# A change to a kernel

A Trainium2 kernel in raw Bass. Each change is traced through the code before it is run; then its result is given, and at the end why.

## The inputs

From the reference program:

~~~python
kernel_name = 'mk_xattn_ffn_d4_seqx_r8_79cab8'
~~~

The reference program's inputs, by name, type and shape:

~~~text
x: float32 [2, 512, 128]
ctx_1024: float32 [2, 77, 128]
mask_Bx1x1xS2_ik0: int32 [2, 1, 1, 77]
mask_1x1xSxS2_fk0: float32 [1, 1, 512, 77]
mask_Bx1xS2_ik1: int32 [2, 1, 77]
L0_xattn_fc_w: float32 [128, 128]
L0_xattn_fc_b: float32 [128]
L0_ffn_W1: float32 [512, 128]
L0_ffn_b1: float32 [512]
L0_ffn_W2: float32 [128, 512]
L0_ffn_b2: float32 [128]
L1_xattn_Wq: float32 [128, 1024]
L1_xattn_bq: float32 [1024]
L1_xattn_Wk: float32 [128, 1024]
L1_xattn_bk: float32 [1024]
L1_xattn_Wv: float32 [128, 1024]
L1_xattn_bv: float32 [1024]
L1_xattn_Wo: float32 [1024, 128]
L1_xattn_bo: float32 [128]
L1_ffn_gate_w: float32 [512, 128]
L1_ffn_up_w: float32 [512, 128]
L1_ffn_down_w: float32 [128, 512]
L1_ffn_s_in: float32 [1]
L1_ffn_s_in_down: float32 [1]
L2_xattn_Wq: float32 [128, 128]
L2_xattn_bq: float32 [128]
L2_xattn_Wk: float32 [128, 128]
L2_xattn_bk: float32 [128]
L2_xattn_Wv: float32 [128, 128]
L2_xattn_bv: float32 [128]
L2_xattn_Wp: float32 [128, 128]
L2_xattn_bp: float32 [128]
L2_ffn_ln1_w: float32 [4, 128]
L2_ffn_ln2_w: float32 [4, 128]
L2_ffn_wq: float32 [4, 128, 1024]
L2_ffn_wk: float32 [4, 128, 256]
L2_ffn_wv: float32 [4, 128, 256]
L2_ffn_wo: float32 [4, 1024, 128]
L2_ffn_wr: float32 [4, 128, 8]
L2_ffn_wg: float32 [4, 8, 128, 256]
L2_ffn_wu: float32 [4, 8, 128, 256]
L2_ffn_wd: float32 [4, 8, 256, 128]
L3_ffn_gate_w: float32 [8, 128]
L3_ffn_w1: float32 [8, 512, 128]
L3_ffn_w2: float32 [8, 128, 512]
L3_ffn_w3: float32 [8, 512, 128]
~~~

## The kernel

This version passes the check below. Parts that the changes do not touch are left out, as marked.

~~~python
from contextlib import ExitStack
import numpy as np
import concourse.bass as bass
# ... lines 4 to 9 stand in the diff
ACT = mybir.ActivationFunctionType
AX = mybir.AxisListType
P = 128
NB, S = 2, 512
TPH = S // P
NT = NB * TPH
SC = 77
NH = 16
HK = NH * SC
NCH = -(-HK // P)
LASTCH = HK - (NCH - 1) * P
HPB = 6
L = 4
NG = 4
HD = 64
NE = 8
# ... lines 26 to 29 left out
BLOCK = 16
STOP = 8
# ... lines 32 to 48 stand in the diff
        spread = sb("spread", [SC, NH, SC])
        half_power = sb("half_power", [P, TPH])
        rope = sb("rope", [P, 4, S])
        expert_id = sb("expert_id", [P, NT, NE])
        expert_id_i = sb("expert_id_i", [P, NT, NE], I32)
# ... lines 54 to 84 left out
        xnT = sb("xnT", [P, NT * P])
# ... lines 86 to 90 left out
        keyB = sb("keyB", [P, NB, NH, SC])
        valB = sb("valB", [P, NCH, NB, P])
        probs = sb("probs", [P, 2, HK])
# ... lines 94 to 96 left out
        big = sb("big", [P, NH * 512])
        probsT = big[:, 0:NCH * 512].rearrange("p (c n) -> p c n", c=NCH)
        qbig = sb("qbig", [P, 8, NB * S])
        ohead = sb("ohead", [P, 8, S])
# ... lines 101 to 115 left out
        nvt = big[:, 0:3 * 1536].rearrange("p (i n) -> p i n", i=3)
        levels = qbig[:, 4:8, :].rearrange("p a n -> p (a n)").bitcast(BF16).rearrange("p (i n) -> p i n", n=512)
        wq_bf, wT_bf = levels[:, 0:3, :], levels[:, 3:6, :]
        xqT_bf, hq_bf, hqT_bf, xq_bf = levels[:, 6:8, :], levels[:, 8:10, :], levels[:, 10:12, :], levels[:, 12, :]
        sgate, hid = ohead[:, 0:2, :], ohead[:, 2:4, :]
# ... lines 121 to 141 stand in the diff
        top_i = sb("top_i", [P, NT, NE], U32)
        top_f = sb("top_f", [P, NT, 2])
        rt = sb("rt", [P, 4, NT])
        hot = sb("hot", [P, 4, NT, NE])
        hbits = sb("hbits", [P, NT, NE])
        hbits2 = sb("hbits2", [P, 2, NT, NE])
        comb = sb("comb", [P, NE, NT])
        ld_x, ld_c, ld_0, ld_f, ld_1, ld_n, ld_2, ld_3 = (
            sem(n) for n in ("ld_x", "ld_ctx", "ld_l0", "ld_ffn0", "ld_l1", "ld_nvfp4", "ld_l2", "ld_misc"))
        consts_pool = sem("consts_pool")
        consts_dve = sem("consts_dve")
        link_d, link_p, sq_summed = sem("link_dve"), sem("link_pool"), sem("squares_summed")
        ln_stats, ln_rstd, xn_ready = sem("ln_stats"), sem("ln_rstd"), sem("xn_ready")
        tp_full, xnT_ready = sem("tp_full"), sem("xnT_ready")
        biased, x_updated = sem("biased"), sem("x_updated")
        y_full = sem("block_out_full")
        prep_full, prep_free = sem("prep_full"), sem("prep_free")
        s_full, s_free, sub_done, exp_done = sem("scores_full"), sem("scores_free"), sem("shifted"), sem("exp_done")
        rec_done, pn_done, tr_full, pT_ready = sem("rec_done"), sem("probs_normed"), sem("probsT_full"), sem("probsT_ready")
        av_full, oT_ready = sem("av_full"), sem("oT_ready")
        q_full, q_ready = sem("q_full"), sem("q_ready")
        h_full, h_ready = sem("h_full"), sem("h_ready")
        w_sums, gamma_full, gamma_ready = sem("weight_sums"), sem("gamma_full"), sem("gamma_ready")
        keys_cleared = sem("keys_cleared")
        tr1_full, pT1_ready, av1_full, oT1_ready = (sem(n) for n in ("probs1T_full", "probs1T_ready", "values1_full", "out1_ready"))
        wmax_ready, gmax_ready, wq_ready, wT_full, wT_ready = (sem(n) for n in ("wmax_ready", "gmax_ready", "wq_ready", "wT_full", "wT_ready"))
        xq_ready, xqT_full, xqT_ready = sem("xq_ready"), sem("xqT_full"), sem("xqT_ready")
        gu_full, silu_done, hid_done, hq_ready, hqT_full, hqT_ready = (sem(n) for n in ("gate_up_full", "silu_done", "hid_done", "hq_ready", "hqT_full", "hqT_ready"))
        ld_aw, ld_wo = sem("ld_attn_w"), sem("ld_wo")
        ld_mw = [sem(f"ld_expert_w_slot{k}") for k in range(2)]
# ... lines 172 to 180 stand in the diff
        sc3_full, sc3_shift, exp3, pn3, tr3, pT3_ready = (sem(n) for n in ("sc3_full", "sc3_shift", "exp3", "pn3", "tr3_full", "pT3_ready"))
        stored = sem("stored")
# ... lines 183 to 191 left out
        def tok(n):
            return slice(n * P, (n + 1) * P)
        def three_banks(n_banks):
# ... lines 195 to 200 stand in the diff
            sp.dma_start(x[:, :, :], a["x"].rearrange("b (t p) d -> p (b t) d", p=P)).then_inc(ld_x, 16)
            sp.dma_start(ctxT[:, :, :], a["ctxT"]).then_inc(ld_c, 16)
# ... lines 203 to 221 left out
            sp.dma_start(rope[:, :, :], a["rope"]).then_inc(ld_3, 16)
            sp.dma_start(ln_w[:, :, :], a["ln_w"]).then_inc(ld_3, 16)
            sp.dma_start(router[:, :, :], a["router"]).then_inc(ld_3, 16)
            sp.dma_start(router3[:, :], a["router3"]).then_inc(ld_3, 16)
            sp.dma_start(mask3_i[:, :, :], a["mask3"].partition_broadcast(P)).then_inc(ld_3, 16)
# ... lines 227 to 248 stand in the diff
            sp.wait_ge(stored, 16)
        @block.gpsimd
        def _(pool):
            link = Link(pool, link_p)
            link(pool.memset(ident[:, :], 0.0))
# ... lines 254 to 259 stand in the diff
                                    fill=0.0, base=0, pattern=[[-8, NH]], channel_multiplier=1))
            link(pool.affine_select(out=head_of_feature[:, :], in_=head_of_feature[:, :], compare_op=ALU.is_ge,
# ... lines 262 to 268 left out
            link(pool.memset(causal_bf[:, :], 0.0))
            pool.affine_select(out=causal_bf[:, :], in_=causal_bf[:, :], compare_op=ALU.is_ge, fill=-1e9,
# ... lines 271 to 278 stand in the diff
                cols = slice(TPH * h, TPH * (h + 1))
                link(pool.tensor_scalar(var_eps[:, cols], mean_var[:, cols, 1], EPS, None, ALU.add))
                pool.tensor_tensor(rstd[:, cols], var_eps[:, cols], half_power[:, :], ALU.pow).then_inc(ln_rstd, 1)
            def add_bias(k, n, h):
# ... lines 283 to 286 left out
                pool.tensor_tensor(half(xb, h), half(x, h),
                                   bias_row[:, n, :].unsqueeze(1).broadcast_to([P, TPH, P]),
                                   ALU.add).then_inc(biased, 1)
            def norm_probs(u):
                pool.wait_ge(rec_done, u + 1)
                pr = probs[:, u % 2, :].rearrange("p (h k) -> p h k", k=SC)
                pool.tensor_tensor(pr, pr, rowrec[:, u % 2, :].unsqueeze(2).broadcast_to([P, NH, SC]),
                                   ALU.mult).then_inc(pn_done, 1)
# ... lines 295 to 303 left out
            if STOP > 1:
                for h in range(NB):
                    add_bias(2 + h, 1, h)
                    if STOP > 2:
                        if h == 0:
                            pool.wait_ge(s_full, NT)
                            pool.memset(keyB[:, :, :, :], 0.0).then_inc(keys_cleared, 1)
# ... lines 311 to 318 left out
            if STOP > 3:
                pool.wait_ge(wmax_ready, 1)
                pool.partition_all_reduce(gmax[:, :], wmax[:, :], P, bass.bass_isa.ReduceOp.max).then_inc(gmax_ready, 1)
# ... lines 322 to 335 left out
            def gather_experts(m, base):
                for k in range(2):
                    for h in range(NB):
                        pool.wait_ge(m["weighted"], (base + k) * 2 + h + 1)
# ... lines 340 to 362 stand in the diff
                        gather_experts(moe2, l * NE + ee * 2)
            if STOP > 6:
                for h in range(NB):
                    rsqrt(13 + h, h, link)
            if STOP > 7:
                for h in range(NB):
                    rsqrt(15 + h, h, link)
                with pool.Fori(0, NE // 2) as ee:
                    gather_experts(moe3, ee * 2)
        @block.tensor
        def _(pe):
# ... lines 374 to 380 left out
            def spread_values(src, n):
                flat = spread[:, :, :].rearrange("k h j -> k (h j)")
                for c in range(NCH):
                    rows = P if c < NCH - 1 else LASTCH
# ... lines 385 to 396 left out
            def turn_probs(u, n):
# ... lines 398 to 400 left out
                for c in range(NCH):
                    rows = P if c < NCH - 1 else LASTCH
# ... lines 403 to 405 left out
            def attend(h, u0, n0, k, w):
# ... lines 407 to 414 left out
                for c in range(NCH):
                    rows = P if c < NCH - 1 else LASTCH
# ... lines 417 to 606 left out
            def rms_features(n, h):
                pe.wait_ge(rms_xn, n + 1)
                if h == 1:
                    pe.wait_ge(rms_xT, n)
# ... lines 611 to 617 left out
            def experts(m, ld, pair, nc_, cols, hbuf):
                F = nc_ * P
                for k in range(2):
                    w = stream[:, k * cols:(k + 1) * cols]
                    ex = pair * 2 + k
                    pe.wait_ge(ld[k], pair * 16 + 16)
                    for h in range(NB):
                        for c in range(nc_):
                            i = nc_ * h + c
                            if i >= 2:
                                pe.wait_ge(m["h_mul"], ex * (2 * nc_) + i - 1)
                            pe.matmul(bank[i % 2], w[:, c * P:(c + 1) * P], xnT[:, h * S:(h + 1) * S],
                                      start=True, stop=True)
                            pe.matmul(bank[3 + i % 2], w[:, F + c * P:F + (c + 1) * P], xnT[:, h * S:(h + 1) * S],
                                      start=True, stop=True).then_inc(m["up_full"], 1)
                    for h in range(NB):
                        pe.wait_ge(m["h_mul"], ex * (2 * nc_) + nc_ * (h + 1))
                        for t in range(TPH):
                            for c in range(nc_):
                                mm = pe.matmul(bank[5 + h][:, tok(t)], hbuf[:, h, c, tok(t)],
# ... lines 638 to 704 stand in the diff
                    for h in range(NB):
                        for t in range(TPH):
                            for j in range(8):
                                mm = pe.matmul(bank[h][:, tok(t)], oT2[:, j, h * S + t * P:h * S + (t + 1) * P],
                                               wo_sb[:, j, :], start=(j == 0), stop=(j == 7))
                        mm.then_inc(ao_full, 1)
                    for h in range(NB):
                        rms_features(l * 4 + 2 + h, h)
                    pe.wait_ge(rms_xT, l * 4 + 4)
# ... lines 714 to 743 left out
        def _(act):
            def features_out(k, h):
                act.wait_ge(tp_full, k)
                nc.scalar.copy(xnT[:, h * S:(h + 1) * S], bank[7]).then_inc(xnT_ready, 1)
# ... lines 748 to 770 left out
            if STOP > 1:
                act.wait_ge(ld_f, 48)
                for h in range(NB):
                    features_out(3 + h, h)
                    for c in range(4):
                        act.wait_ge(h_full, 4 * h + c + 1)
                        nc.scalar.activation(dense_h[:, h, c, :], bank[c], ACT.Relu,
                                             bias=b1c[:, c:c + 1]).then_inc(h_ready, 1)
            if STOP > 2:
# ... lines 780 to 782 left out
                def query_out(h, j, b):
                    act.wait_ge(q_full, 8 * h + j + 1)
                    nc.scalar.activation(qbig[:, j, h * S:(h + 1) * S], bank[b], ACT.Identity,
                                         bias=l1bqk[:, 0, j:j + 1]).then_inc(q_ready, 1)
                for j in range(8):
                    query_out(0, j, 3 + j % 4)
                for h in range(NB):
# ... lines 790 to 802 left out
                    for j in range(8):
                        act.wait_ge(av1_full, 8 * h + j + 1)
                        nc.scalar.copy(ohead[:, j, :], bank[5 + j % 2]).then_inc(oT1_ready, 1)
            if STOP > 3:
                for m in range(3):
                    act.wait_ge(wT_full, m + 1)
                    nc.scalar.copy(wT_bf[:, m, :], bank[m].bitcast(BF16)[:, 0:512]).then_inc(wT_ready, 1)
                def input_out(h):
                    act.wait_ge(xqT_full, h + 1)
                    nc.scalar.copy(xqT_bf[:, h, :], bank[7].bitcast(BF16)[:, 0:512]).then_inc(xqT_ready, 1)
                input_out(0)
                for n in range(NT + 1):
# ... lines 815 to 822 left out
                    if n >= 1:
                        act.wait_ge(hqT_full, n)
                        nc.scalar.copy(hqT_bf[:, (n - 1) % 2, :], bank[4].bitcast(BF16)[:, 0:512]).then_inc(hqT_ready, 1)
            if STOP > 4:
                for h in range(NB):
                    features_out(7 + h, h)
                for h in range(NB):
                    act.wait_ge(q_full, 17 + h)
                    nc.scalar.activation(qbig[:, 0, h * S:(h + 1) * S], bank[h], ACT.Identity,
                                         bias=l2bqk[:, 0:1]).then_inc(q_ready, 1)
                for h in range(NB):
                    attend(h, 2 * NT + TPH * h, NT + TPH * h, 8.0 ** -0.5)
            def rms_out(l, which, h):
                n = l * 4 + 2 * which + h
                act.wait_ge(rms_tp, n + 1)
                nc.scalar.activation(xnT[:, h * S:(h + 1) * S], bank[7], ACT.Copy,
                                     scale=ln_now[:, which:which + 1]).then_inc(rms_xT, 1)
            def experts(m, base, nc_):
                for k in range(2):
                    for i in range(2 * nc_):
                        n = (base + k) * (2 * nc_) + i
                        act.wait_ge(m["up_full"], n + 1)
# ... lines 845 to 879 stand in the diff
                    nc.scalar.activation(rt[:, 1, :], rt[:, 0, :], ACT.Exp).then_inc(top_exp, 1)
                    with act.Fori(0, NE // 2) as ee:
                        experts(moe2, l * NE + ee * 2, 2)
            if STOP > 6:
                for h in range(NB):
                    features_out(9 + h, h)
                for h in range(NB):
                    act.wait_ge(sc3_shift, h + 1)
                    nc.scalar.activation(probs[:, h, 0:TPH * SC], probs[:, h, 0:TPH * SC], ACT.Exp).then_inc(exp3, 1)
                for h in range(NB):
                    act.wait_ge(tr3, h + 1)
                    nc.scalar.copy(probs1T[:, h, :], bank[3 + h][0:SC, :]).then_inc(pT3_ready, 1)
            if STOP > 7:
                for h in range(NB):
                    features_out(11 + h, h)
                act.wait_ge(top_gap, L + 1)
                nc.scalar.activation(hot[:, 0:2, :, :], hot[:, 0:2, :, :], ACT.Exp).then_inc(top_exp, 1)
# ... lines 897 to 899 left out
        def _(dve):
# ... lines 901 to 915 left out
            def place_values(n):
                for c in range(NCH):
                    rows = P if c < NCH - 1 else LASTCH
# ... lines 919 to 1036 left out
            if STOP > 2:
# ... lines 1038 to 1040 left out
                for n in range(12):
                    dve.wait_ge(prep_full, P1 + n + 1)
                    if n < 8:
                        for e in range(2):
                            rows = slice(64 * e, 64 * e + 64)
# ... lines 1046 to 1137 left out
            def rms_half(n, h):
                for t in range(TPH * h, TPH * (h + 1)):
                    ins = nc.vector.scalar_tensor_tensor(xn[:, t, :], y[:, t, :], 1.0, y[:, t, :], ALU.mult, ALU.mult,
                                                         accum_out=sq_sum[:, t:t + 1])
# ... lines 1142 to 1144 left out
                nc.vector.tensor_scalar(var_eps[:, cols], sq_sum[:, cols], 1.0 / P, EPS, ALU.mult,
                                        ALU.add).then_inc(sq_ready, 1)
# ... lines 1147 to 1150 left out
            def add_clipped(n, h, src):
                nc.vector.tensor_tensor(half(y, h), half(y, h), src, ALU.add).then_inc(y_sum, 1)
# ... lines 1153 to 1158 left out
            def top_two(link, gap_sem=None):
# ... lines 1160 to 1165 left out
                if gap_sem is not None:
# ... lines 1167 to 1171 left out
            def blend(w1, w2, link):
                link(nc.vector.tensor_tensor(hot[:, 2, :, :], hot[:, 2, :, :], w1.unsqueeze(2).broadcast_to([P, NT, NE]), ALU.mult))
                link(nc.vector.tensor_tensor(hot[:, 3, :, :], hot[:, 3, :, :], w2.unsqueeze(2).broadcast_to([P, NT, NE]), ALU.mult))
                return nc.vector.tensor_tensor(comb[:, :, :].rearrange("p e t -> p t e"), hot[:, 2, :, :],
                                               hot[:, 3, :, :], ALU.add)
            def experts(m, base, e0, nc_, hbuf):
                for k in range(2):
                    for i in range(2 * nc_):
                        n = (base + k) * (2 * nc_) + i
                        dve.wait_ge(m["silu"], n + 1)
                        nc.vector.tensor_tensor(hbuf[:, i // nc_, i % nc_, :], bank[3 + i % 2], sil[:, i % 2, :],
                                                ALU.mult).then_inc(m["h_mul"], 1)
# ... lines 1184 to 1195 stand in the diff
                dve.wait_ge(xn_ready, 12)
                with dve.Fori(0, L) as l:
# ... lines 1198 to 1234 stand in the diff
                        rms_half(l * 4 + 2 + h, h)
                    rlink = Link(dve, link_r, l * ROUTER_LINKS)
# ... lines 1237 to 1241 left out
                    rlink(nc.vector.tensor_scalar(rt[:, 2, :], rt[:, 1, :], 1.0, None, ALU.add))
                    rlink(nc.vector.reciprocal(rt[:, 2, :], rt[:, 2, :]))
                    rlink(nc.vector.tensor_tensor(rt[:, 3, :], rt[:, 2, :], rt[:, 1, :], ALU.mult))
                    blend(rt[:, 2, :], rt[:, 3, :], rlink).then_inc(link_r, 1)
                    assert rlink.n + 1 == ROUTER_LINKS, rlink.n
                    with dve.Fori(0, NE // 2) as ee:
# ... lines 1248 to 1254 stand in the diff
                    dve.wait_ge(x_updated, 11 + h)
                    if STOP > 6:
                        norm_half(13 + h, h, x)
            if STOP > 6:
                link(nc.vector.tensor_scalar(keep3[:, :, :], mask3_i[:, :, :], 0.0, None, ALU.not_equal))
                link(nc.vector.tensor_scalar(fill3[:, :, :], keep3[:, :, :], 1e10, -1e10, ALU.mult, ALU.add))
                DROP = 0.1 / (P * 256)
                for h in range(NB):
# ... lines 1263 to 1269 left out
                    nc.vector.tensor_tensor(pr, pr, rowmax[:, h, 0:TPH].unsqueeze(2).broadcast_to([P, TPH, SC]),
                                            ALU.subtract).then_inc(sc3_shift, 1)
                for h in range(NB):
# ... lines 1273 to 1277 left out
                    nc.vector.tensor_tensor(pr, pr, rowrec[:, h, 0:TPH].unsqueeze(2).broadcast_to([P, TPH, SC]),
                                            ALU.mult).then_inc(pn3, 1)
# ... lines 1280 to 1283 left out
            if STOP > 7:
                dve.wait_ge(lg_full, L + 1)
# ... lines 1286 to 1300 left out
                nc.vector.tensor_tensor(keep[:, 1, :, :], keep[:, 1, :, :], g1, ALU.subtract).then_inc(top_gap, 1)
                dve.wait_ge(top_gap, L + 1)
                dve.wait_ge(top_exp, L + 1)
                link(nc.vector.tensor_tensor(hot[:, 0:2, :, :].rearrange("p i t e -> p i (t e)"),
                                             hot[:, 0:2, :, :].rearrange("p i t e -> p i (t e)"),
                                             keep[:, :, :, :].rearrange("p i t e -> p i (t e)"), ALU.mult))
                link(nc.vector.tensor_reduce(rt[:, 0:2, :], hot[:, 0:2, :, :], AX.X, ALU.add))
                link(nc.vector.reciprocal(rt[:, 2:4, :], rt[:, 0:2, :]))
                link(blend(rt[:, 2, :], rt[:, 3, :], link))
# ... lines 1310 to 1316 stand in the diff
    a["x"] = v["x"]
    c = v["ctx_1024"]
# ... lines 1319 to 1347 left out
    def swapped(w):
# ... lines 1349 to 1371 left out
~~~

## The check

Each version is built for the chip and then run in the instruction-level simulator with its race detector on. The run must end, and the outputs must be finite and agree with the reference within bounds. A version can fail by a data race, a semaphore race, a deadlock, NaN or inf, wrong values, a read of memory that it has not written, or a refusal by the build. The simulator fills memory that was never written with NaN and refuses most reads of bytes that still belong to an earlier tile.

## Change 1, to the kernel above

~~~diff
--- before.py
+++ after.py
@@ -4,6 +4,7 @@
 from concourse import mybir
 F32 = mybir.dt.float32
 BF16 = mybir.dt.bfloat16
+F16 = mybir.dt.float16
 U32 = mybir.dt.uint32
 I32 = mybir.dt.int32
 ALU = mybir.AluOpType
@@ -32,17 +33,21 @@
 AW = dict(q=0, qs=256, k=512, ks=640, v=768)
 AW_COLS = 832
 UNITS = NB * 2 * TPH * 2
+AHEAD = 3
+SLOTS = 4
+ITEMS = 13
 def transformer_program(nc, a, out):
     with ExitStack() as ctx:
         def sb(name, shape, dt=F32):
             return ctx.enter_context(nc.sbuf_tensor(name, shape, dt))
         def sem(name):
             return ctx.enter_context(nc.semaphore(name))
-        bank = [ctx.enter_context(nc.psum_tensor(f"bank{i}", [P, 512], F32)) for i in range(5)]
-        scores3 = ctx.enter_context(nc.psum_tensor("scores3", [P, 3, 512], F32))
-        bank = [scores3[:, 0, :], scores3[:, 1, :], scores3[:, 2, :]] + [b[:, :] for b in bank]
+        psum = ctx.enter_context(nc.psum_tensor("psum", [P, 8, 512], F32))
+        scores3 = psum[:, 0:3, :]
+        bank = [psum[:, i, :] for i in range(8)]
         ident = sb("ident", [P, P])
         ident_bf = sb("ident_bf", [P, P], BF16)
+        ident_h = sb("ident_h", [P, P], F16)
         causal_bf = sb("causal_bf", [P, P], BF16)
         head_of_feature = sb("head_of_feature", [P, NH])
         head_of_pair = sb("head_of_pair", [P, NCH, NH])
@@ -121,21 +126,24 @@
         aw = wide[:, 0, 0:AW_COLS]
         wo_sb = wide[:, 1, :].rearrange("p (j n) -> p j n", j=8)
         stream = wide[:, 2:5, :].rearrange("p a n -> p (a n)")
-        qT, kT = qbig[:, 0:2, :], qbig[:, 2, :]
-        rope_c = qbig[:, 3, :].rearrange("p (i n) -> p i n", i=2)
-        rope_s = qbig[:, 4, :].rearrange("p (i n) -> p i n", i=2)
-        vG = qbig[:, 5, 0:NT * HD].rearrange("p (t d) -> p t d", t=NT)
-        acc = qbig[:, 6, :].rearrange("p (t d) -> p t d", t=NT)
-        pbuf, pTs = ohead[:, 0:4, :], ohead[:, 4:6, :]
+        qT, kT = qbig[:, 0:4, :].rearrange("p (i j) n -> p i j n", i=2), qbig[:, 4:6, :]
+        vG = qbig[:, 6, :].rearrange("p (i t d) -> p i t d", i=2, t=NT)
+        acc = qbig[:, 7, :].rearrange("p (t d) -> p t d", t=NT)
+        rope_c, rope_s = (keyB[:, i, :, :].rearrange("p h k -> p (h k)")[:, 0:2 * S].rearrange("p (i n) -> p i n", i=2)
+                          for i in range(2))
+        pbuf = ohead[:, 0:SLOTS, :]
+        p_high = ohead[:, 4:6, :].rearrange("p a n -> p (a n)").bitcast(F16).rearrange("p (i n) -> p i n", i=SLOTS)
+        p_low = ohead[:, 6:8, :].rearrange("p a n -> p (a n)").bitcast(F16).rearrange("p (i n) -> p i n", i=SLOTS)
+        pT = probs[:, :, 0:2 * S].rearrange("p i (e n) -> p i e n", e=2)
         oT2 = big[:, :].rearrange("p (j n) -> p j n", j=8)
         sil = ohead[:, 0:2, :]
         hmo2 = ohead[:, 2:6, :].rearrange("p (h c) n -> p h c n", h=2)
         hmo3 = big[:, 0:4096].rearrange("p (h c n) -> p h c n", h=2, c=4)
         weighted = ohead[:, 6:8, :]
-        negmax = sb("negmax", [P, 4])
-        psums = sb("psums", [P, 4])
-        precs = sb("precs", [P, 4])
-        squares = sb("squares", [P, P])
+        negmax = sb("negmax", [P, AHEAD])
+        psums = sb("psums", [P, SLOTS])
+        precs = sb("precs", [P, SLOTS])
+        free = sb("free", [P, 6])
         sq_sum = sb("sq_sum", [P, NT])
         logits = sb("logits", [P, NT, NE])
         top = sb("top", [P, NT, NE])
@@ -172,9 +180,9 @@
         ld_mw3 = [sem(f"ld_expert3_w_slot{k}") for k in range(2)]
         sq_ready, rms_rstd, rms_xn, rms_tp, rms_xT = (sem(n) for n in ("squares_ready", "rms_rstd", "rms_xn", "rms_tp", "rms_xT"))
         y_sum, y_ready = sem("y_sum"), sem("y_ready")
-        v_full, v_ready, rp_full, rp_read, rope_out = (sem(n) for n in ("v_full", "v_ready", "rope_full", "rope_read", "rope_out"))
-        s2_full, max_done, exp2_done, rec2_done, pn2_done = (sem(n) for n in ("s2_full", "max_done", "exp2_done", "rec2_done", "pn2_done"))
-        tr2_full, pt_act, pt_dve, o2_full, o2_ready, ao_full = (sem(n) for n in ("tr2_full", "pt_by_act", "pt_by_dve", "o2_full", "o2_ready", "attn_out_full"))
+        item_full, item_read, v_ready, rope_out = (sem(n) for n in ("item_full", "item_read", "v_ready", "rope_out"))
+        s2_full, max_done, exp2_done, rec2_done, high_done, low_done = (sem(n) for n in ("s2_full", "max_done", "exp2_done", "rec2_done", "high_done", "low_done"))
+        tr2_full, pT2_ready, o2_full, o2_ready, ao_full = (sem(n) for n in ("tr2_full", "pT2_ready", "o2_full", "o2_ready", "attn_out_full"))
         lg_full, top_gap, top_exp, link_r = sem("logits_full"), sem("top_gap"), sem("top_exp"), sem("link_router")
         moe2 = {n: sem(n + "2") for n in ("up_full", "silu", "h_mul", "down_full", "weighted", "acc_done")}
         moe3 = {n: sem(n + "3") for n in ("up_full", "silu", "h_mul", "down_full", "weighted", "acc_done")}
@@ -195,6 +203,13 @@
             if n_banks == 2:
                 return scores3[:, 0:2, 0:HPB * SC].rearrange("p b (h k) -> p b h k", k=SC)
             return scores3[:, 2, 0:4 * SC].rearrange("p (h k) -> p h k", k=SC)
+        QUERY_TILES = (3, 0, 2, 1)
+        def unit(j):
+            return j // 16, (j // 8) % 2, QUERY_TILES[(j // 2) % TPH], j % 2
+        def keys_of(j):
+            return P * (unit(j)[2] + 1)
+        def item_at(j):
+            return (j - 3) // 2 if j >= 3 and j % 2 and (j - 3) // 2 < ITEMS else None
         block = ctx.enter_context(nc.Block())
         @block.sync
         def _(sp):
@@ -227,22 +242,21 @@
             if STOP > 5:
                 sp.wait_ge(x_updated, 6)
                 with sp.Fori(0, L) as l:
-                    sp.wait_ge(ao_full, l * 2)
                     sp.dma_start(wo_sb, a["wo"][l]).then_inc(ld_wo, 16)
                     with sp.Fori(0, NG) as g:
-                        sp.wait_ge(rp_full, (l * NG + g) * 6)
+                        sp.wait_ge(item_full, (l * NG + g) * ITEMS + 1)
                         sp.dma_start(aw, a["attn_w"][l * NG + g]).then_inc(ld_aw, 16)
                     with sp.Fori(0, NE // 2) as ee:
                         for k in range(2):
                             ex = l * NE + ee * 2 + k
-                            sp.wait_ge(moe2["acc_done"], ex * 2)
+                            sp.wait_ge(moe2["acc_done"], ex * 2 + 1)
                             sp.dma_start(stream[:, k * 768:(k + 1) * 768], a["expert_w"][ex]).then_inc(ld_mw[k], 16)
             if STOP > 7:
-                sp.wait_ge(moe2["acc_done"], 2 + 2 * L * NE)
+                sp.wait_ge(moe2["acc_done"], 3 + 2 * L * NE)
                 with sp.Fori(0, NE // 2) as ee:
                     for k in range(2):
                         ex = ee * 2 + k
-                        sp.wait_ge(moe3["acc_done"], ex * 2)
+                        sp.wait_ge(moe3["acc_done"], ex * 2 + 1)
                         sp.dma_start(stream[:, k * 1536:(k + 1) * 1536], a["expert3_w"][ex]).then_inc(ld_mw3[k], 16)
             sp.wait_ge(x_updated, 2 * STOP)
             sp.dma_start(out.rearrange("b (t p) d -> p (b t) d", p=P), x[:, :, :]).then_inc(stored, 16)
@@ -254,6 +268,7 @@
             link(pool.affine_select(out=ident[:, :], in_=ident[:, :], compare_op=ALU.not_equal, fill=1.0,
                                     base=0, pattern=[[-1, P]], channel_multiplier=1))
             pool.tensor_copy(ident_bf[:, :], ident[:, :])
+            pool.tensor_copy(ident_h[:, :], ident[:, :])
             pool.tensor_copy(spread[:, :, :], ident[0:SC, 0:SC].unsqueeze(1).broadcast_to([SC, NH, SC]))
             link(pool.memset(head_of_feature[:, :], 1.0))
             link(pool.affine_select(out=head_of_feature[:, :], in_=head_of_feature[:, :], compare_op=ALU.is_ge,
@@ -271,8 +286,9 @@
                                base=0, pattern=[[-1, P]], channel_multiplier=1)
             link(pool.iota(expert_id_i[:, :, :], [[0, NT], [1, NE]], base=0, channel_multiplier=0))
             pool.tensor_copy(expert_id[:, :, :], expert_id_i[:, :, :])
-            pool.memset(squares[:, 0:2], 0.0).then_inc(moe2["acc_done"], 2)
-            pool.memset(squares[:, 2:4], 0.0).then_inc(moe3["acc_done"], 2)
+            pool.memset(free[:, 0:2], 0.0).then_inc(moe2["acc_done"], 3)
+            pool.memset(free[:, 2:4], 0.0).then_inc(moe3["acc_done"], 3)
+            pool.memset(free[:, 4:6], 0.0).then_inc(item_full, 1)
             pool.memset(half_power[:, :], -0.5).then_inc(consts_pool, 1)
             def rsqrt(k, h, link):
                 pool.wait_ge(ln_stats, k)
@@ -340,23 +356,30 @@
                         pool.tensor_tensor(half(acc, h), half(acc, h),
                                            weighted[:, h, :].rearrange("p (t d) -> p t d", t=TPH), ALU.add)\
                             .then_inc(m["acc_done"], 1)
+            def rotate(n, parity, i):
+                if i == 0 or i % 2:
+                    return
+                st = i // 2 - 1
+                pool.wait_ge(item_read, n * (ITEMS - 1) + i)
+                dst = kT[:, parity, :] if st < 2 else qT[:, parity, (st - 2) // 2, :]
+                pool.tensor_tensor(dst[:, (st % 2) * S:(st % 2 + 1) * S], rope_c[:, st % 2, :],
+                                   rope_s[:, st % 2, :], ALU.add).then_inc(rope_out, 1)
             if STOP > 5:
                 with pool.Fori(0, L) as l:
                     for h in range(NB):
                         rms_rsqrt(l * 4 + h, h, link)
-                    with pool.Fori(0, NG) as g:
+                    for i in range(ITEMS):
+                        rotate(l * NG, 0, i)
+                    for g in range(NG):
                         it = l * NG + g
-                        for st in range(6):
-                            pool.wait_ge(rp_read, it * 6 + st + 1)
-                            dst = kT if st < 2 else qT[:, (st - 2) // 2, :]
-                            pool.tensor_tensor(dst[:, (st % 2) * S:(st % 2 + 1) * S], rope_c[:, st % 2, :],
-                                               rope_s[:, st % 2, :], ALU.add).then_inc(rope_out, 1)
                         for j in range(UNITS):
-                            n = P * ((j // 2) % TPH + 1)
+                            n = keys_of(j)
                             pool.wait_ge(rec2_done, it * UNITS + j + 1)
-                            pool.tensor_tensor(pbuf[:, j % 4, 0:n], pbuf[:, j % 4, 0:n],
-                                               precs[:, j % 4:j % 4 + 1].broadcast_to([P, n]), ALU.mult)\
-                                .then_inc(pn2_done, 1)
+                            pool.tensor_tensor(p_high[:, j % SLOTS, 0:n], pbuf[:, j % SLOTS, 0:n],
+                                               precs[:, j % SLOTS:j % SLOTS + 1].broadcast_to([P, n]), ALU.mult)\
+                                .then_inc(high_done, 1)
+                            if g + 1 < NG and item_at(j) is not None:
+                                rotate(it + 1, (g + 1) % 2, item_at(j))
                     for h in range(NB):
                         rms_rsqrt(l * 4 + 2 + h, h, link)
                     with pool.Fori(0, NE // 2) as ee:
@@ -638,67 +661,78 @@
                                                w[:, 2 * F + c * P:2 * F + (c + 1) * P],
                                                start=(c == 0), stop=(c == nc_ - 1))
                         mm.then_inc(m["down_full"], 1)
-            def unit(j):
-                return j // 16, (j // 8) % 2, (j // 2) % TPH, j % 2
+            def project(n, i, b, n_banks):
+                if i == 0:
+                    pe.wait_ge(ld_aw, n * 16 + 16)
+                if i == n_banks:
+                    pe.wait_ge(v_ready, n + 1)
+                elif i > n_banks or n_banks == 1:
+                    pe.wait_ge(item_read, n * (ITEMS - 1) + i - n_banks + (i == 0))
+                if i == 0:
+                    for t in range(NT):
+                        mm = pe.matmul(bank[b][:, t * HD:(t + 1) * HD], xnT[:, tok(t)], aw[:, AW["v"]:AW["v"] + HD],
+                                       start=True, stop=True)
+                else:
+                    st, swapped = divmod(i - 1, 2)
+                    h = st % 2
+                    o = AW["ks" if swapped else "k"] if st < 2 else AW["qs" if swapped else "q"] + (st - 2) // 2 * P
+                    mm = pe.matmul(bank[b], aw[:, o:o + P], xnT[:, h * S:(h + 1) * S], start=True, stop=True)
+                mm.then_inc(item_full, 1)
             if STOP > 5:
                 pe.wait_ge(ld_3, 80)
                 with pe.Fori(0, L) as l:
                     for h in range(NB):
                         rms_features(l * 4 + h, h)
-                    with pe.Fori(0, NG) as g:
+                    pe.wait_ge(rms_xT, l * 4 + 2)
+                    for i in range(ITEMS):
+                        project(l * NG, i, i % 4, 4)
+                    for g in range(NG):
                         it = l * NG + g
-                        pe.wait_ge(rms_xT, l * 4 + 2)
-                        pe.wait_ge(ld_aw, it * 16 + 16)
-                        pe.wait_ge(exp2_done, it * UNITS)
-                        for n in range(NT):
-                            mm = pe.matmul(bank[0][:, n * HD:(n + 1) * HD], xnT[:, tok(n)], aw[:, AW["v"]:AW["v"] + HD],
-                                           start=True, stop=True)
-                        mm.then_inc(v_full, 1)
-                        for st in range(6):
-                            h, o = st % 2, (AW["k"] if st < 2 else AW["q"] + (st - 2) // 2 * P)
-                            os_ = AW["ks"] if st < 2 else AW["qs"] + (st - 2) // 2 * P
-                            if st >= 2:
-                                pe.wait_ge(rp_read, it * 6 + st - 1)
-                            pe.matmul(bank[1 + 2 * h], aw[:, o:o + P], xnT[:, h * S:(h + 1) * S], start=True, stop=True)
-                            pe.matmul(bank[2 + 2 * h], aw[:, os_:os_ + P], xnT[:, h * S:(h + 1) * S],
-                                      start=True, stop=True).then_inc(rp_full, 1)
+                        q_now, k_now, v_now = qT[:, g % 2], kT[:, g % 2], vG[:, g % 2]
                         pe.wait_ge(v_ready, it + 1)
                         pe.wait_ge(rope_out, it * 6 + 6)
                         def scores(j):
                             b, p, qt, e = unit(j)
                             n = P * (qt + 1)
                             rows = slice(64 * e, 64 * e + 64)
-                            if j >= 3:
-                                pe.wait_ge(exp2_done, it * UNITS + j - 2)
-                            pe.matmul(bank[j % 3][:, 0:n], qT[rows, p, b * S + qt * P:b * S + (qt + 1) * P],
-                                      kT[rows, b * S:b * S + n], start=True, stop=False)
-                            pe.matmul(bank[j % 3][:, n - P:n], ident_bf[:, :], causal_bf[:, :],
+                            if j >= AHEAD:
+                                pe.wait_ge(exp2_done, it * UNITS + j - AHEAD + 1)
+                            pe.matmul(bank[j % AHEAD][:, 0:n], q_now[rows, p, b * S + qt * P:b * S + (qt + 1) * P],
+                                      k_now[rows, b * S:b * S + n], start=True, stop=False)
+                            pe.matmul(bank[j % AHEAD][:, n - P:n], ident_bf[:, :], causal_bf[:, :],
                                       start=False, stop=True).then_inc(s2_full, 1)
                         def turn(j):
                             b, p, qt, e = unit(j)
-                            pe.wait_ge(pn2_done, it * UNITS + j + 1)
+                            pe.wait_ge(low_done, it * UNITS + j + 1)
+                            if j >= 2:
+                                pe.wait_ge(pT2_ready, it * UNITS + j - 1)
                             for kb in range(qt + 1):
-                                mm = pe.transpose(bank[3 + j % 2][:, tok(kb)], pbuf[:, j % 4, tok(kb)], ident[:, :])
+                                for part in (p_high, p_low):
+                                    mm = pe.matmul(bank[4 + e][:, tok(kb)], part[:, j % SLOTS, tok(kb)], ident_h[:, :],
+                                                   start=(part is p_high), stop=(part is p_low))
                             mm.then_inc(tr2_full, 1)
-                        def values(j):
-                            b, p, qt, e = unit(j)
-                            pe.wait_ge(pt_dve if j % 2 else pt_act, it * (UNITS // 2) + j // 2 + 1)
-                            if j % 8 == 0 and j >= 16:
-                                pe.wait_ge(o2_ready, it * 4 + j // 8 - 1)
+                        def values(m):
+                            b, p, qt, _ = unit(2 * m)
+                            pe.wait_ge(pT2_ready, it * UNITS + 2 * m + 2)
+                            if m % 4 == 0 and m >= 8:
+                                pe.wait_ge(o2_ready, it * 4 + m // 4 - 1)
                             for kb in range(qt + 1):
-                                mm = pe.matmul(bank[5 + p][64 * e:64 * e + 64, tok(qt)], vG[:, TPH * b + kb, :],
-                                               pTs[:, j % 2, tok(kb)], start=(kb == 0), stop=(kb == qt))
-                            if j % 8 == 7:
+                                for e in range(2):
+                                    mm = pe.matmul(bank[6 + p][64 * e:64 * e + 64, tok(qt)], v_now[:, TPH * b + kb, :],
+                                                   pT[:, m % 2, e, tok(kb)], start=(kb == 0), stop=(kb == qt))
+                            if m % 4 == 3:
                                 mm.then_inc(o2_full, 1)
-                        for j in range(3):
+                        for j in range(AHEAD):
                             scores(j)
-                        for j in range(UNITS + 1):
-                            if j + 3 < UNITS:
-                                scores(j + 3)
-                            if j < UNITS:
-                                turn(j)
-                            if j >= 1:
-                                values(j - 1)
+                        for j in range(UNITS):
+                            if j + AHEAD < UNITS:
+                                scores(j + AHEAD)
+                            turn(j)
+                            if j % 2 == 1 and j >= 3:
+                                values(j // 2 - 1)
+                            if g + 1 < NG and item_at(j) is not None:
+                                project(it + 1, item_at(j), 3, 1)
+                        values(UNITS // 2 - 1)
                     pe.wait_ge(ld_wo, l * 16 + 16)
                     pe.wait_ge(exp2_done, (l + 1) * (NG * UNITS))
                     pe.wait_ge(o2_ready, (l + 1) * (NG * 4))
@@ -845,35 +879,39 @@
                         if i >= 2:
                             act.wait_ge(m["h_mul"], n - 1)
                         nc.scalar.activation(sil[:, i % 2, :], bank[i % 2], ACT.Silu).then_inc(m["silu"], 1)
+            def values_in(n, parity, b):
+                act.wait_ge(item_full, n * ITEMS + 2)
+                nc.scalar.copy(vG[:, parity].rearrange("p t d -> p (t d)"), bank[b]).then_inc(v_ready, 1)
             if STOP > 5:
                 act.wait_ge(ld_3, 80)
                 with act.Fori(0, L) as l:
                     for h in range(NB):
                         rms_out(l, 0, h)
-                    with act.Fori(0, NG) as g:
+                    values_in(l * NG, 0, 0)
+                    for g in range(NG):
                         it = l * NG + g
-                        act.wait_ge(v_full, it + 1)
-                        nc.scalar.copy(qbig[:, 5, 0:NT * HD], bank[0]).then_inc(v_ready, 1)
                         def exp_unit(j):
-                            n = P * ((j // 2) % TPH + 1)
+                            n = keys_of(j)
                             act.wait_ge(max_done, it * UNITS + j + 1)
-                            nc.scalar.activation(pbuf[:, j % 4, 0:n], bank[j % 3][:, 0:n], ACT.Exp,
-                                                 bias=negmax[:, j % 4:j % 4 + 1],
-                                                 accum_out=psums[:, j % 4:j % 4 + 1]).then_inc(exp2_done, 1)
-                        for j in range(3):
+                            nc.scalar.activation(pbuf[:, j % SLOTS, 0:n], bank[j % AHEAD][:, 0:n], ACT.Exp,
+                                                 bias=negmax[:, j % AHEAD:j % AHEAD + 1],
+                                                 accum_out=psums[:, j % SLOTS:j % SLOTS + 1]).then_inc(exp2_done, 1)
+                        for j in range(AHEAD):
                             exp_unit(j)
-                        for j in range(UNITS + 1):
-                            if j + 3 < UNITS:
-                                exp_unit(j + 3)
-                            if j < UNITS and j % 2 == 0:
-                                n = P * ((j // 2) % TPH + 1)
-                                act.wait_ge(tr2_full, it * UNITS + j + 1)
-                                nc.scalar.copy(pTs[:, 0, 0:n], bank[3][:, 0:n]).then_inc(pt_act, 1)
-                            if j >= 1 and j % 8 == 0:
-                                i = j // 8 - 1
-                                act.wait_ge(o2_full, it * 4 + i + 1)
-                                pair = big[:, bass.ds((g * 2 + i % 2) * (NB * S) + (i // 2) * S, S)]
-                                nc.scalar.copy(pair, bank[5 + i % 2]).then_inc(o2_ready, 1)
+                        def out_ready(i):
+                            act.wait_ge(o2_full, it * 4 + i + 1)
+                            nc.scalar.copy(oT2[:, g * 2 + i % 2, (i // 2) * S:(i // 2 + 1) * S], bank[6 + i % 2]).then_inc(o2_ready, 1)
+                        for j in range(UNITS):
+                            if j + AHEAD < UNITS:
+                                exp_unit(j + AHEAD)
+                            n = keys_of(j)
+                            act.wait_ge(tr2_full, it * UNITS + j + 1)
+                            nc.scalar.copy(pT[:, (j // 2) % 2, j % 2, 0:n], bank[4 + j % 2][:, 0:n]).then_inc(pT2_ready, 1)
+                            if g + 1 < NG and item_at(j) == 0:
+                                values_in(it + 1, (g + 1) % 2, 3)
+                            if j % 8 == 2 and j > 8:
+                                out_ready(j // 8 - 1)
+                        out_ready(3)
                     for h in range(NB):
                         rms_out(l, 1, h)
                     act.wait_ge(top_gap, l + 1)
@@ -1184,12 +1222,19 @@
                     for h in range(NB):
                         n = (base + k) * 2 + h
                         dve.wait_ge(m["down_full"], n + 1)
-                        dve.wait_ge(m["acc_done"], n + 1)
+                        dve.wait_ge(m["acc_done"], n + 2)
                         w = comb[:, bass.ds(e0 + k, 1), TPH * h:TPH * (h + 1)].rearrange("p e t -> p (e t)")
                         nc.vector.tensor_tensor(weighted[:, h, :].rearrange("p (t d) -> p t d", t=TPH),
                                                 bank[5 + h].rearrange("p (t d) -> p t d", t=TPH),
                                                 w.unsqueeze(2).broadcast_to([P, TPH, P]), ALU.mult)\
                             .then_inc(m["weighted"], 1)
+            def rope_product(n, i, b):
+                st, swapped = divmod(i - 1, 2)
+                dve.wait_ge(item_full, n * ITEMS + i + 2)
+                if st >= 2:
+                    dve.wait_ge(rope_out, n * 6 + st - 1)
+                nc.vector.tensor_tensor((rope_s if swapped else rope_c)[:, st % 2, :], bank[b],
+                                        rope[:, (2 if st < 2 else 0) + swapped, :], ALU.mult).then_inc(item_read, 1)
             ROUTER_LINKS = 10
             if STOP > 5:
                 dve.wait_ge(ld_3, 80)
@@ -1198,37 +1243,38 @@
                     nc.vector.tensor_copy(ln_now[:, :], ln_w[:, :, bass.ds(l, 1)].rearrange("p w l -> p (w l)"))
                     for h in range(NB):
                         rms_half(l * 4 + h, h)
-                    with dve.Fori(0, NG) as g:
+                    for i in range(1, ITEMS):
+                        rope_product(l * NG, i, i % 4)
+                    for g in range(NG):
                         it = l * NG + g
-                        for st in range(6):
-                            i = 2 if st < 2 else 0
-                            b = 1 + 2 * (st % 2)
-                            dve.wait_ge(rp_full, it * 6 + st + 1)
-                            if st >= 2:
-                                dve.wait_ge(rope_out, it * 6 + st - 1)
-                            nc.vector.tensor_tensor(rope_c[:, st % 2, :], bank[b], rope[:, i, :], ALU.mult)
-                            nc.vector.tensor_tensor(rope_s[:, st % 2, :], bank[b + 1], rope[:, i + 1, :],
-                                                    ALU.mult).then_inc(rp_read, 1)
                         def row_max(j):
-                            n = P * ((j // 2) % TPH + 1)
+                            n = keys_of(j)
                             dve.wait_ge(s2_full, it * UNITS + j + 1)
-                            nc.vector.tensor_reduce(negmax[:, j % 4:j % 4 + 1], bank[j % 3][:, 0:n], AX.X, ALU.max,
+                            nc.vector.tensor_reduce(negmax[:, j % AHEAD:j % AHEAD + 1], bank[j % AHEAD][:, 0:n], AX.X, ALU.max,
                                                     negate=True).then_inc(max_done, 1)
                         def row_rec(j):
                             dve.wait_ge(exp2_done, it * UNITS + j + 1)
-                            nc.vector.reciprocal(precs[:, j % 4:j % 4 + 1], psums[:, j % 4:j % 4 + 1]).then_inc(rec2_done, 1)
-                        for j in range(3):
+                            nc.vector.reciprocal(precs[:, j % SLOTS:j % SLOTS + 1], psums[:, j % SLOTS:j % SLOTS + 1]).then_inc(rec2_done, 1)
+                        def low_part(j):
+                            n = keys_of(j)
+                            dve.wait_ge(high_done, it * UNITS + j + 1)
+                            nc.vector.scalar_tensor_tensor(p_low[:, j % SLOTS, 0:n], pbuf[:, j % SLOTS, 0:n],
+                                                           precs[:, j % SLOTS:j % SLOTS + 1], p_high[:, j % SLOTS, 0:n],
+                                                           ALU.mult, ALU.subtract).then_inc(low_done, 1)
+                        for j in range(AHEAD):
                             row_max(j)
                         row_rec(0)
+                        row_rec(1)
+                        low_part(0)
                         for j in range(UNITS):
-                            if j + 3 < UNITS:
-                                row_max(j + 3)
+                            if j + AHEAD < UNITS:
+                                row_max(j + AHEAD)
+                            if j + 2 < UNITS:
+                                row_rec(j + 2)
                             if j + 1 < UNITS:
-                                row_rec(j + 1)
-                            if j % 2 == 1:
-                                n = P * ((j // 2) % TPH + 1)
-                                dve.wait_ge(tr2_full, it * UNITS + j + 1)
-                                nc.vector.tensor_copy(pTs[:, 1, 0:n], bank[4][:, 0:n]).then_inc(pt_dve, 1)
+                                low_part(j + 1)
+                            if g + 1 < NG and item_at(j):
+                                rope_product(it + 1, item_at(j), 3)
                     for h in range(NB):
                         dve.wait_ge(ao_full, l * 2 + h + 1)
                         add_clipped(l * 4 + h, h, bank[h].rearrange("p (t d) -> p t d", t=TPH))
@@ -1248,7 +1294,7 @@
                         dve.wait_ge(link_r, (l + 1) * ROUTER_LINKS)
                         experts(moe2, l * NE + ee * 2, ee * 2, 2, hmo2)
                     for h in range(NB):
-                        dve.wait_ge(moe2["acc_done"], (l + 1) * (2 * NE) + 1 + h)
+                        dve.wait_ge(moe2["acc_done"], (l + 1) * (2 * NE) + 2 + h)
                         add_clipped(l * 4 + 2 + h, h, half(acc, h))
                 for h in range(NB):
                     nc.vector.tensor_tensor(half(x, h), half(x, h), half(y, h), ALU.add).then_inc(x_updated, 1)
@@ -1310,7 +1356,7 @@
                 with dve.Fori(0, NE // 2) as ee:
                     experts(moe3, ee * 2, ee * 2, 4, hmo3)
                 for h in range(NB):
-                    dve.wait_ge(moe3["acc_done"], 2 * NE + 1 + h)
+                    dve.wait_ge(moe3["acc_done"], 2 * NE + 2 + h)
                     nc.vector.tensor_tensor(half(x, h), half(x, h), half(acc, h), ALU.add).then_inc(x_updated, 1)
 def host_layout(v):
     a = {}
~~~

### Trace

1. Hunks in order.
- Header: adds F16, AHEAD=3, SLOTS=4, ITEMS=13. One PSUM tensor `psum` [P,8,512] replaces scores3 plus five banks. Adds `ident_h`.
- Views: qT and kT are doubled by parity over qbig 0:6, vG is in qbig 6, acc in qbig 7. rope_c/rope_s move into keyB, p_high/p_low into ohead 4:8, pT into probs. `squares` goes and `free` comes.
- Semaphores: item_full, item_read, high_done, low_done and pT2_ready replace the old set.
- Helpers: `unit`, `keys_of`, `item_at`.
- SP: the ao_full wait goes, aw waits on item_full, acc_done offsets rise by one.
- Pool: fills `ident_h`, the initial acc_done becomes 3, item_full starts at 1. `rotate` is interleaved with the high parts.
- PE: `project` is interleaved with scores, turn and values. ACT: values_in, pT copies, out_ready. DVE: rope_product, row_max, row_rec, low_part.

2. Shapes. keyB holds 16*77 = 1232 floats per batch and 1024 are used. probs has 1232 and 1024 are used. ohead 4:6 is 1024 fp32, so 2048 F16, four slots of 512. The vG view is 2*8*64 = 1024. PSUM is 8 banks of 2 KiB, which is all of it. `squares` frees 512 bytes while `ident_h` takes 256 and `free` 24. All views fit.

3. acc_done offsets. The weighted slot for n needs item n-2 gathered, which is 3 + (n-1) = n+2, and the line says `n + 2`. The load for ex needs ex-2 done: 3 + 2(ex-1) = 2ex+1, as written. The layer end for h=0 is 3 + 2*NE*(l+1) - 1, which matches `+ 2 + h`. The arithmetic is consistent.

4. Could item_full be a semaphore race, given that Pool and PE both increment it? The first aw load waits for 1, which only Pool can supply, and `project` item 0 waits on `ld_aw`. Every PE increment therefore follows Pool's. After n groups the count is 13n+1, the value the next aw load waits for. That closes it.

5. Dropped `ao_full` wait before the wo load. For l=1, SP has already waited in layer 0 for ex=7, acc_done >= 15, so experts 0 to 5 of that layer were gathered. Their PE matmuls follow the wo matmuls, and the Trainium skill's TensorE page says matmuls complete in program order. The old readers are finished.

6. Prologue, banks i%4. Item 4 reuses bank 0 and waits `v_ready`. Item 5 waits item_read 1, so item 1 has left bank 1. Item 12 waits 8, the last user of bank 0. Pool runs all the rotations, then PE waits `rope_out` 6 before scores touch banks 0 to 2. DVE item 5 (st=2) waits rope_out 1, which Pool gives after item_read 2. The prologue progresses.

7. Slot reuse for a middle unit, j=10. Scores(10) waits exp2_done 8, so exp(7) has released bank 1 and negmax slot 1. Exp(10) writes pbuf slot 2 after row_max(10). DVE issued low_part(6) in trip 5, before row_max(10) in trip 7, and low_part(6) had waited for high(6). p_high slot 2 is written by high(10), whose chain starts at PE scores(10) in trip 7, after turn(6) in trip 6. pT slot 1 (m=5) is filled after turn(10), and values(3) ran in trip 9. No overwrite is found here.

8. Output banks. values(8) waits o2_ready it*4+1, and ACT gives it at j=10 by out_ready(0); its o2_full comes from values(3) in PE trip 9. values(12) waits for 2, given at j=18. PE's final values(15) waits for all pT copies, which also frees banks 4 and 5 for the next group. This closes.

9. Can the interleaved rope items stall? `item_at` gives item i at j = 2i+3, for j=3 to 27. For g=0, item 0 is at j=3, item 1 at j=5 and item 2 at j=7. PE trip 3 projects V, and ACT trip 3 copies it out. PE trip 5 projects item 1 after v_ready, and DVE trip 5 reads it. In Pool trip 5, `rotate` returns at once because i is odd. All engines pass.

10. Item 2 at j=7, with n=1 in layer 0. Pool trip 7 issues high(7), then `rotate(it + 1, ...)` with i=2 runs `pool.wait_ge(item_read, n * (ITEMS - 1) + i)`, which needs 14. The prologue gave 12 and DVE trip 5 gave 13. The 14th comes only from `rope_product(it + 1, item_at(j), 3)` in DVE trip 7.

11. What comes before that on DVE trip 7: row_max(10), row_rec(9), then `low_part(j + 1)`, which is low_part(8), with `dve.wait_ge(high_done, it * UNITS + j + 1)` and its j=8, so high_done >= 9. rope_product stands after it. Pool's counts at that point: high(0) to high(7) give high_done = 8. The ninth is high(8), in Pool trip 8, behind the rotate wait of trip 7.

12. Could anything else break this? item_read is incremented only in rope_product, and high_done only in Pool's unit loop. Both waits sit in the engine's own program order, so neither later instruction can go first. Pool waits for DVE's rope_product(2), and DVE waits for Pool's high(8). This is a cycle independent of timing. The odd item at j=5 escaped because rotate does not wait for odd items.

13. The effect on the others: PE turn(8) waits for low_done 9 and ACT stops behind it. SP waits for a later item_full, so nothing frees the pair.

14. Anything earlier? F16 output on Pool and DVE goes to SBUF, and the F16 matmul with `ident_h` accumulates in fp32 PSUM, both operands F16. `ident_h` is written by Pool before consts_pool. Operand partitions match, and no illegal operand is visible. Left-out lines, such as the acc initialisation, cannot be judged.

15. Weighing: the counts, banks and slots traced hold, but the wait order between Pool and DVE at j=7 of the first group in the first layer closes a certain cycle. No earlier race or refusal was found. The forecast is a deadlock.

Verdict before the run: it deadlocks (chance of passing: 3 in 100).

### Result

The version deadlocked.

~~~text
DeadlockException: Deadlock detected!
simulate(): machine quiescent with 10 timeline(s) still parked — deadlock:
  Core 0: DVE waits for PL, PL waits for DVE.
  The program has branches, so an instruction said to be still to come may never run.
  Core 0: DVE is stuck at I-7457 (TensorScalarPtr, kernel.py:1261): high_done (Sem180) is 8 and must be >= 9. PL I-381 (TensorTensor, kernel.py:378) adds 1 on each pass of its loop, and PL is stuck in that loop at I-415; 127 more instructions would add to it.
  Core 0: PL is stuck at I-415 (TensorTensor, kernel.py:365): item_read (Sem173) is 13 and must be >= 14. DVE I-7305 (TensorTensor, kernel.py:1236) adds 1 on each pass of its loop, and DVE is stuck in that loop at I-7457; 47 more instructions would add to it.
  Core 0: SP is stuck at I-9155 (FusedRegOps, just before kernel.py:248): item_full (Sem172) is 17 and must be >= 27. PE I-2145 (Matmult, kernel.py:673) adds 1 on each pass of its loop, and PE is stuck in that loop at I-2340; 51 more instructions would add to it.
  Core 0: PE is stuck at I-2340 (EventSemaphore, just before kernel.py:711): low_done (Sem18
~~~

## Trying a fix

Steps 10 to 12 found this fault. The message matches: `high_done` is 8 where DVE's `low_part(8)` needs 9, and Pool's `rotate` finds `item_read` at 13 and needs 14. DVE must issue `rope_product` before that `low_part`; every later even item shares the slip.

~~~diff
--- before.py
+++ after.py
@@ -1272,8 +1272,8 @@
                             if j + 2 < UNITS:
                                 row_rec(j + 2)
+                            if g + 1 < NG and item_at(j):
+                                rope_product(it + 1, item_at(j), 3)
                             if j + 1 < UNITS:
                                 low_part(j + 1)
-                            if g + 1 < NG and item_at(j):
-                                rope_product(it + 1, item_at(j), 3)
                     for h in range(NB):
                         dve.wait_ge(ao_full, l * 2 + h + 1)
~~~

In trip 7 `rope_product` needs only PE's item 2, which follows `turn(7)`, and that needs `low_part(7)` from DVE trip 6. It raises `item_read` to 14, Pool reaches high(8), and `low_part(8)` runs. The same order serves every even item. Counts and slots are unchanged; no new cycle is seen. The remaining risk is a later race or a wrong value that the deadlock hid, mainly where views share `ohead`, `keyB` or `probs` with left-out lines. Chance of passing: 85 in 100.

The patched version passed the check.

The passing run confirms that the order of DVE's last two steps in a trip was the fault; the patched version was not run on a chip. The patch cures the cycle, in every trip that holds an even item. It also adds an order, in trips with odd items too: `low_part(j + 1)` now stands behind a projection that PE issues after `turn(j)`. The product could also stand ahead of `row_rec(j + 2)`, where the code shows no cycle. The "must" above is too strong: Pool's `rotate` placed behind high(j + 1) would, by the code, break the cycle as well.

## Why change 1 failed

Each wait holds back its own engine's later instructions. The Trainium skill's PSUM page states that the VectorE and GpSimdE queues are strict FIFO, so a chip would hang too (not run).

Before the change, each group finished its products and rotations ahead of its first unit: Pool's loop over `st` stood before its loop over `j`, and DVE's likewise. No rotation could then stand between two units, so within a group neither engine's side work waited behind the other's unit work.

The trace in hindsight. Steps 10 and 11 decided it. Step 4's count is borne out as well: item_full at 17 is 1 + 13 + 3, and SP needs 27, which is 2 × 13 + 1.

Step 13 is wrong about ACT, by the code: in trip 8 ACT parks at `exp_unit(11)`, whose wait for `max_done` 12 needs row_max(11) in DVE trip 8, so it stops behind DVE before it reaches its `tr2_full` wait for turn(8). The deadlock forecast does not rest on that clause.

Step 14 left the acc initialisation open because its lines are left out. The deadlock does not settle that; the patched version, which differs only in the order of DVE's two calls, passed the check with those lines unchanged.

Steps 5 and 8, and step 7 from high(10) on, were not reached by the failing run either (scores(10), row_max(10) and exp(10) come before the stall). The patched version's pass covers them in the simulator only.

To carry over. When side work is interleaved into software-pipelined loops on two engines, write out for each kind of trip the order of waits and increments on each: a wait must not need work that the other engine issues behind a wait which only the first engine's later instructions can meet, directly or through a third engine.
